# A change to a kernel

A Trainium2 kernel in Tile. Each change is traced through the code before it is run; then its result is given, and at the end why.

## The inputs

The reference program's inputs, by name, type and shape:

~~~text
L0_attn_x: float32 [16, 256, 128]
L0_attn_W_in: float32 [128, 256]
L0_attn_conv_x_w: float32 [4, 1, 128]
L0_attn_conv_x_b: float32 [128]
L0_attn_conv_z_w: float32 [4, 1, 128]
L0_attn_conv_z_b: float32 [128]
L0_attn_W_xdbl: float32 [128, 96]
L0_attn_W_dt: float32 [64, 128]
L0_attn_inv_dt: float32 [128]
L0_attn_D: float32 [128]
L0_attn_W_out: float32 [256, 128]
L0_attn_b_out: float32 [128]
L0_ffn_Wqkv: float32 [6, 128, 3072]
L0_ffn_q_scale: float32 [6, 64]
L0_ffn_k_scale: float32 [6, 64]
L0_ffn_Wo: float32 [6, 1024, 128]
L0_ffn_ln_g: float32 [6, 128]
L0_ffn_ln_b: float32 [6, 128]
L0_ffn_W1: float32 [6, 128, 682]
L0_ffn_b1: float32 [6, 682]
L0_ffn_W2: float32 [6, 341, 128]
L0_ffn_b2: float32 [6, 128]
~~~

## The kernel

This version passes the check below.

~~~python
from contextlib import ExitStack
import concourse.bass as bass
import concourse.tile as tile
from concourse import mybir
from concourse._compat import with_exitstack
from concourse.masks import make_identity
FP = mybir.dt.float32
BF = mybir.dt.bfloat16
I32 = mybir.dt.int32
AF = mybir.ActivationFunctionType
ALU = mybir.AluOpType
AX = mybir.AxisListType
B, L, DM = 16, 256, 128
NT = B * L
DEPTH = 6
H, DH, W = 16, 64, 32
NP = H // 2
DI = 341
CH = [(0, 128), (128, 128), (256, DI - 256)]
NS, DTR = 16, 64
G = 512
NG = NT // G
NB = L // 128
VW = DH + 1
@with_exitstack
def tile_kernel(ctx: ExitStack, tc: tile.TileContext, a, out):
    nc = tc.nc
    PSUM = bass.MemoryType.PSUM
    const = ctx.enter_context(tc.tile_pool(name="const", bufs=1))
    wts = ctx.enter_context(tc.tile_pool(name="wts", bufs=1))
    p = ctx.enter_context(tc.tile_pool(name="at", bufs=1))
    ff = ctx.enter_context(tc.tile_pool(name="ff", bufs=1))
    mb = ctx.enter_context(tc.tile_pool(name="mb", bufs=1))
    far = ctx.enter_context(tc.tile_pool(name="far", bufs=2, space=bass.MemoryType.DRAM))
    pst = ctx.enter_context(tc.tile_pool(name="pst", bufs=1, space=PSUM))
    psz = ctx.enter_context(tc.tile_pool(name="psz", bufs=2, space=PSUM))
    def pair(name, which):
        return pst.tile([128, 1024], FP, name=name, tag=which)
    def bank(name):
        return psz.tile([128, G], FP, name=name, tag="z")
    xT = const.tile([128, B, L + 1], FP, name="xT")
    nc.gpsimd.memset(xT[64:128, :, 0:1], 0.0)
    halves = ((slice(0, 64), 0), (slice(64, 128), 1))
    x_rows = a["x"].rearrange("(n p) d -> p n d", p=128)
    out_rows = out.rearrange("(n p) d -> p n d", p=128)
    ident = const.tile([128, 128], FP, name="ident")
    make_identity(nc, ident)
    mhalf = const.tile([128, 4], FP, name="mhalf")
    nc.gpsimd.memset(mhalf, -0.5)
    mask_f = p.tile([128, 3, 64], FP, name="mask_f")
    nc.gpsimd.dma_start(out=mask_f, in_=a["mask"])
    mask = const.tile([128, 3, 64], BF, name="mask")
    nc.vector.tensor_copy(mask, mask_f)
    ident_h = const.tile([128, 128], BF, name="ident_h")
    nc.vector.tensor_copy(ident_h, ident)
    rot = const.tile([128, NB, 4, DH], FP, name="rot")
    nc.gpsimd.dma_start(out=rot, in_=a["rot"])
    lnp = const.tile([128, 2, DEPTH], FP, name="lnp")
    nc.gpsimd.dma_start(out=lnp, in_=a["ln"])
    b1 = const.tile([128, DEPTH, 6], FP, name="b1")
    nc.gpsimd.dma_start(out=b1, in_=a["b1"])
    b2 = const.tile([128, DEPTH], FP, name="b2")
    nc.gpsimd.dma_start(out=b2, in_=a["b2"])
    w_in = const.tile([128, 2 * DM], FP, name="w_in")
    nc.gpsimd.dma_start(out=w_in, in_=a["W_in"])
    w_xd = const.tile([128, DTR + 2 * NS], FP, name="w_xd")
    nc.gpsimd.dma_start(out=w_xd, in_=a["W_xdbl"])
    w_dt = const.tile([DTR, DM], FP, name="w_dt")
    nc.gpsimd.dma_start(out=w_dt, in_=a["W_dt"])
    w_out = const.tile([128, 2, DM], FP, name="w_out")
    nc.gpsimd.dma_start(out=w_out, in_=a["W_out"].rearrange("(c p) m -> p c m", p=128))
    mp = const.tile([128, 13], FP, name="mp")
    nc.gpsimd.dma_start(out=mp, in_=a["mp"])
    wqkv_of, wo_of, ffw_of, tab_of = {}, {}, {}, {}
    def load_wqkv(layer, i):
        w = wts.tile([128, H * DH], FP, name=f"wqkv{i}")
        nc.sync.dma_start(out=w, in_=a["Wqkv"][layer, :, i * 1024 : (i + 1) * 1024])
        wqkv_of[layer, i] = w
    def load_wo(layer):
        wo = wts.tile([128, NP, DM], FP, name="wo", bufs=2)
        nc.sync.dma_start(out=wo, in_=a["Wo"][layer].rearrange("(c p) m -> p c m", p=128))
        wo_of[layer] = wo
    def load_ffn_weights(layer):
        w1 = wts.tile([128, 2 * DI], FP, name="w1")
        nc.sync.dma_start(out=w1, in_=a["W1"][layer])
        w2 = wts.tile([128, 3, DM], FP, name="w2")
        for c, (c0, n) in enumerate(CH):
            nc.sync.dma_start(out=w2[0:n, c, :], in_=a["W2"][layer, c0 : c0 + n, :])
        ffw_of[layer] = w1, w2
    def load_tab(layer):
        qks = wts.tile([128, 4 * DH], FP, name="qks", bufs=2)
        nc.gpsimd.dma_start(out=qks, in_=a["qks"][layer].partition_broadcast(128))
        tab = wts.tile([128, NB, 4 * DH], FP, name="tab", bufs=2)
        nc.vector.tensor_tensor(
            tab,
            rot.rearrange("p n f d -> p n (f d)"),
            qks.unsqueeze(1).to_broadcast([128, NB, 4 * DH]),
            ALU.mult,
        )
        tab_of[layer] = tab
    def bn_rows(pool, mv, xt, which):
        for i in which:
            st = pool.tile([128, 6], FP, name="st", bufs=2)
            nc.vector.bn_stats(st, xt[:, i, :])
            nc.vector.bn_aggr(mv[:, i, :], st)
    def row_rstd(pool, mv):
        rstd = pool.tile([128, 4], FP, name="rstd", bufs=2)
        nc.vector.tensor_scalar_add(rstd, mv[:, :, 1], 1e-5)
        nc.gpsimd.tensor_tensor(rstd, rstd, mhalf, ALU.pow)
        return rstd
    def row_stats(pool, xt):
        mv = pool.tile([128, 4, 2], FP, name="mv", bufs=2)
        bn_rows(pool, mv, xt, range(4))
        return mv, row_rstd(pool, mv)
    def normed(pool, to, xt, mv, rstd):
        shift = pool.tile([128, 4], FP, name="shift", bufs=2)
        nc.vector.scalar_tensor_tensor(shift, mv[:, :, 0], -1.0, rstd, ALU.mult, ALU.mult)
        for i in range(4):
            nc.scalar.activation(
                to[:, i, :], xt[:, i, :], AF.Identity,
                bias=shift[:, i : i + 1], scale=rstd[:, i : i + 1],
            )
    def turned(xt, name):
        pt = bank(name)
        for i in range(4):
            nc.tensor.transpose(pt[:, i * 128 : (i + 1) * 128], xt[:, i, :], ident)
        return pt
    def load_rows(pool, g, name, tag=None):
        xt = pool.tile([128, 4, DM], FP, name=name, tag=tag or name)
        nc.sync.dma_start(out=xt, in_=x_rows[:, 4 * g : 4 * g + 4, :])
        return xt
    def first_norm(g):
        xt = load_rows(ff, g, "xt")
        normed(ff, xt, xt, *row_stats(ff, xt))
        pt = turned(xt, "pt1")
        for hh, o in halves:
            nc.scalar.copy(
                xT[hh, 2 * g : 2 * g + 2, o : o + L], pt[hh].rearrange("p (s t) -> p s t", s=2)
            )
    s_of = {}
    def before_scan(g, to):
        xt = load_rows(mb, g, "xt_", "pad")
        yield
        mv = mb.tile([128, 4, 2], FP, name="mv", bufs=2)
        bn_rows(mb, mv, xt, range(2))
        yield
        bn_rows(mb, mv, xt, range(2, 4))
        stats = mv, row_rstd(mb, mv)
        yield
        normed(mb, xt, xt, *stats)
        yield
        pt = turned(xt, "pt1")
        xg = mb.tile([128, G], FP, name="xg", tag="q")
        nc.scalar.copy(xg, pt)
        yield
        cvs = []
        for half in range(2):
            pz = bank("pz")
            nc.tensor.matmul(
                pz, w_in[:, half * 128 : (half + 1) * 128], xg, start=True, stop=True
            )
            pad = mb.tile([128, 2, L + 3], FP, name="pad", tag="pad")
            nc.gpsimd.memset(pad[:, :, 0:1], 0.0)
            nc.gpsimd.memset(pad[:, :, L + 1 : L + 3], 0.0)
            nc.scalar.copy(pad[:, :, 1 : L + 1], pz.rearrange("p (s t) -> p s t", s=2))
            yield
            cv = mb.tile([128, 2, L], FP, name=f"cv{half}")
            k0 = 5 * half
            nc.vector.tensor_scalar(
                cv, pad[:, :, 0:L], mp[:, k0 : k0 + 1], mp[:, k0 + 4 : k0 + 5],
                ALU.mult, ALU.add,
            )
            for k in range(1, 4):
                nc.vector.scalar_tensor_tensor(
                    cv, pad[:, :, k : k + L], mp[:, k0 + k : k0 + k + 1], cv,
                    ALU.mult, ALU.add,
                )
                if k == 1:
                    yield
            cvs.append(cv.rearrange("p s t -> p (s t)"))
            yield
        for cv in cvs:
            nc.scalar.activation(cv, cv, AF.Silu)
        u, z = cvs
        to["z"] = far.tile([128, G], FP, name="z")
        nc.sync.dma_start(out=to["z"], in_=z)
        yield
        pl = bank("pl")
        nc.tensor.matmul(pl[0 : DTR + 2 * NS], w_xd, u, start=True, stop=True)
        low = mb.tile([DTR + 2 * NS, G], FP, name="low", tag="w")
        nc.scalar.copy(low, pl[0 : DTR + 2 * NS])
        rows = to["rows"] = far.tile([2, NS, G], FP, name="rows")
        nc.sync.dma_start(
            out=rows.rearrange("r n t -> (r n) t"), in_=low[DTR : DTR + 2 * NS]
        )
        yield
        pd = bank("pd")
        nc.tensor.matmul(pd, w_dt, low[0:DTR], start=True, stop=True)
        delta = v = mb.tile([128, G], FP, name="v", bufs=2)
        nc.vector.tensor_scalar(v, pd, mp[:, 10:11], mp[:, 10:11], ALU.add, ALU.add)
        e = mb.tile([128, G], FP, name="e")
        nc.scalar.activation(e, v, AF.Abs)
        nc.scalar.activation(e, e, AF.Exp, scale=-1.0)
        yield
        w = mb.tile([128, G], FP, name="w", tag="w")
        nc.vector.tensor_scalar_add(w, e, 2.0)
        nc.vector.reciprocal(w[:, 0:L], w[:, 0:L])
        yield
        nc.vector.reciprocal(w[:, L:G], w[:, L:G])
        nc.gpsimd.tensor_tensor(w, w, e, ALU.mult)
        w2_ = e
        nc.gpsimd.tensor_tensor(w2_, w, w, ALU.mult)
        yield
        q = mb.tile([128, G], FP, name="q", tag="q")
        nc.vector.tensor_scalar_mul(q, w2_, 1.0 / 17.0)
        for k in range(7, 0, -1):
            nc.vector.scalar_tensor_tensor(q, q, 1.0 / (2 * k + 1), w2_, ALU.add, ALU.mult)
            if k in (5, 3):
                yield
        yield
        nc.vector.scalar_tensor_tensor(q, q, 1.0, w, ALU.add, ALU.mult)
        nc.vector.tensor_scalar_max(v, v, 0.0)
        nc.vector.scalar_tensor_tensor(delta, q, 2.0, v, ALU.mult, ALU.add)
        yield
        du = mb.tile([128, G], FP, name="du", bufs=2)
        nc.vector.tensor_tensor(du, delta, u, ALU.mult)
        nc.gpsimd.memset(delta[:, L : L + 1], 1e30)
        y = mb.tile([128, G], FP, name="y", bufs=2)
        nc.vector.tensor_scalar_mul(y, u, mp[:, 11:12])
        to.update(delta=delta, du=du, y=y)
        yield
    def states(g, of):
        rows, delta, du, y = of["rows"], of["delta"], of["du"], of["y"]
        bc, dA, hs = {}, {}, {}
        for n in range(-2, NS + 1):
            if n + 2 < NS:
                bc[n + 2] = mb.tile([128, 2, G], FP, name="bc", bufs=3)
                nc.sync.dma_start(out=bc[n + 2], in_=rows[:, n + 2, :].partition_broadcast(128))
            if 0 <= n - 1:
                nc.gpsimd.tensor_tensor(hs[n - 1], bc[n - 1][:, 1, :], hs[n - 1], ALU.mult)
                nc.gpsimd.tensor_tensor(y, y, hs[n - 1], ALU.add)
            if 0 <= n < NS:
                hs[n] = mb.tile([128, G], FP, name="hs", bufs=2)
                nc.vector.tensor_tensor_scan(
                    hs[n], dA[n], bc[n][:, 0, :], 0.0, ALU.mult, ALU.add
                )
            if 0 <= n + 1 < NS:
                dA[n + 1] = mb.tile([128, G], FP, name="dA", bufs=2)
                nc.scalar.activation(dA[n + 1], delta, AF.Exp, scale=-float(n + 2))
                nc.gpsimd.tensor_tensor(
                    bc[n + 1][:, 0, :], bc[n + 1][:, 0, :], du, ALU.mult
                )
            if n == NS - 1:
                z = of["zt"] = mb.tile([128, G], FP, name="z", tag="pad")
                nc.sync.dma_start(out=z, in_=of["z"])
            yield
        po = bank("po")
        nc.tensor.matmul(po, w_out[:, 0, :], y, start=True, stop=False)
        nc.tensor.matmul(po, w_out[:, 1, :], of["zt"], start=False, stop=True)
        nc.scalar.activation(y, po, AF.Identity, bias=mp[:, 12:13])
        s_of[g] = far.tile([128, G], FP, name="s", bufs=NG)
        nc.sync.dma_start(out=s_of[g], in_=y)
        yield
    def feed_forward(layer, g):
        if g == 0:
            load_ffn_weights(layer)
        w1, w2 = ffw_of[layer]
        yield
        yield
        pt = bank("pt1")
        for i in range(4):
            c0 = (i % NB) * 128
            nc.tensor.transpose(
                pt[:, i * 128 : (i + 1) * 128], xT[:, 2 * g + i // NB, c0 : c0 + 128], ident
            )
        pt = pt.rearrange("p (n d) -> p n d", n=4)
        stats = row_stats(ff, pt)
        yield
        xt = ff.tile([128, 4, DM], FP, name="xt")
        normed(ff, xt, pt, *stats)
        yield
        yield
        pt = turned(xt, "pt1")
        xn = ff.tile([128, G], FP, name="xn")
        nc.scalar.activation(
            xn, pt, AF.Identity,
            bias=lnp[:, 1, layer : layer + 1], scale=lnp[:, 0, layer : layer + 1],
        )
        yield
        yield
        yield
        u = ff.tile([128, 3, G], FP, name="u")
        for c, (c0, n) in enumerate(CH):
            ph = pair("ph", "cab"[c])
            for i in range(2):
                nc.tensor.matmul(
                    ph[0:n, i * G : (i + 1) * G],
                    w1[:, i * DI + c0 : i * DI + c0 + n],
                    xn,
                    start=True,
                    stop=True,
                )
            gl = ff.tile([128, G], FP, name="gl", bufs=2)
            nc.scalar.activation(
                gl[0:n], ph[0:n, G : 2 * G], AF.Gelu, bias=b1[0:n, layer, 3 + c : 4 + c]
            )
            nc.vector.scalar_tensor_tensor(
                u[0:n, c, :],
                ph[0:n, 0:G],
                b1[0:n, layer, c : c + 1],
                gl[0:n],
                ALU.add,
                ALU.mult,
            )
        yield
        yield
        po = bank("po")
        for c, (c0, n) in enumerate(CH):
            nc.tensor.matmul(po, w2[0:n, c, :], u[0:n, c, :], start=(c == 0), stop=(c == 2))
        for hh, o in halves:
            res = xT[hh, 2 * g : 2 * g + 2, o : o + L]
            nc.vector.scalar_tensor_tensor(
                res,
                po[hh].rearrange("p (s t) -> p s t", s=2),
                b2[hh, layer : layer + 1],
                res,
                ALU.add,
                ALU.add,
            )
        if layer == DEPTH - 1:
            ending.append(g)
        yield
    def end(g):
        xr = load_rows(ff, g, "xr")
        sT = ff.tile([128, G], FP, name="sT")
        nc.sync.dma_start(out=sT, in_=s_of[g])
        sg = ff.tile([128, 2, L], FP, name="xn")
        for hh, o in halves:
            nc.scalar.activation(sg[hh], xT[hh, 2 * g : 2 * g + 2, o : o + L], AF.Silu)
        sg = sg.rearrange("p s t -> p (s t)")
        nc.vector.tensor_tensor(sg, sg, sT, ALU.mult)
        pt = bank("pt1")
        for i in range(4):
            cc = slice(i * 128, (i + 1) * 128)
            nc.tensor.transpose(pt[:, cc], sg[:, cc], ident)
        nc.vector.tensor_tensor(xr, pt.rearrange("p (n d) -> p n d", n=4), xr, ALU.add)
        nc.sync.dma_start(out=out_rows[:, 4 * g : 4 * g + 4, :], in_=xr)
    BL = B * NB
    blocks = [dict(layer=n // BL, s=n % BL // NB, blk=n % NB) for n in range(DEPTH * BL)]
    vts = [const.tile([128, 2, NP, VW], FP, name=f"vt{i}") for i in range(NB)]
    v2s = [const.tile([128, 4, NP * VW], FP, name=f"v2{i}") for i in range(NB)]
    kTs = [const.tile([128, NP, W + L], FP, name=f"kT{i}") for i in range(2)]
    for t in vts:
        nc.gpsimd.memset(t[:, :, :, DH : DH + 1], 1.0)
    for o in (0, 64):
        nc.gpsimd.memset(v2s[0][o : o + W, 0, :], 0.0)
    for t in kTs:
        nc.gpsimd.memset(t[:, :, 0:W], 0.0)
    def product(n, i, pq):
        b = blocks[n]
        layer, s, blk = b["layer"], b["s"], b["blk"]
        if n % BL == 0:
            load_wqkv(layer, i)
        wq = wqkv_of[layer, i]
        xb = xT[:, s, blk * 128 : (blk + 1) * 128]
        for c in range(2):
            cc = slice(c * 512, (c + 1) * 512)
            nc.tensor.matmul(pq[:, cc], xb, wq[:, cc], start=True, stop=True)
        return pq
    def project(n, i):
        pq = blocks[n]["pq"] = product(n, i, pair("pq", "b"))
        sq = p.tile([128, 1024], FP, name="sq", bufs=2)
        nc.scalar.activation(sq, pq, AF.Square)
        blocks[n]["sq"] = sq
    def rotate(n, i):
        b = blocks[n]
        blk, pq = b["blk"], b["pq"]
        tab = tab_of[b["layer"]]
        cos = tab[:, blk, 2 * i * DH : (2 * i + 1) * DH]
        sin = tab[:, blk, (2 * i + 1) * DH : (2 * i + 2) * DH]
        t1 = p.tile([128, 1024], FP, name="t1", bufs=4)
        nc.vector.tensor_tensor(
            t1.rearrange("p (h d) -> p h d", h=H),
            pq.rearrange("p (h d) -> p h d", h=H),
            cos.unsqueeze(1).to_broadcast([128, H, DH]),
            ALU.mult,
        )
        t2 = p.tile([128, 1024], FP, name="t2")
        nc.vector.tensor_tensor(
            t2.rearrange("p (h f d) -> p h f d", h=H, f=2),
            pq.rearrange("p (h f d) -> p h f d", h=H, f=2)[:, :, ::-1, :],
            sin.rearrange("p (f d) -> p f d", f=2)
            .unsqueeze(1)
            .to_broadcast([128, H, 2, DH // 2]),
            ALU.mult,
        )
        nc.gpsimd.tensor_tensor(t1, t1, t2, ALU.add)
        b.setdefault("qk", []).append(t1)
    def values(n):
        b = blocks[n]
        blk = b["blk"]
        pq = product(n, 2, pair("pq", "c"))
        vt = vts[blk]
        nc.scalar.copy(
            vt[:, :, :, 0:DH].rearrange("p r c d -> p c r d"),
            pq.rearrange("p (c r d) -> p c r d", c=NP, r=2),
        )
        vt = vt.rearrange("p r c d -> p r (c d)")
        v2 = v2s[blk]
        for r in range(2):
            o = r * 64
            if blk:
                before = vts[blk - 1].rearrange("p r c d -> p r (c d)")
                nc.sync.dma_start(out=v2[o : o + W, 0, :], in_=before[96:128, r, :])
            nc.sync.dma_start(out=v2[o + W : o + 64, 0, :], in_=vt[0:W, r, :])
            for j in range(1, 4):
                nc.sync.dma_start(
                    out=v2[o : o + 64, j, :], in_=vt[W * (j - 1) : W * (j + 1), r, :]
                )
    def lengths(n, i):
        b = blocks[n]
        if i == 0:
            b["ss"] = p.tile([128, 2 * H], FP, name="ss", bufs=2)
        nc.vector.tensor_reduce(
            b["ss"][:, i * H : (i + 1) * H],
            b["sq"].rearrange("p (h d) -> p h d", h=H),
            AX.X,
            ALU.add,
        )
    def scale(n):
        b = blocks[n]
        ss = b["ss"]
        nc.vector.tensor_scalar_max(ss, ss, 1e-24)
        y = p.tile([128, 2 * H], FP, name="y", bufs=2)
        yi = y.bitcast(I32)
        nc.vector.tensor_scalar(yi, ss.bitcast(I32), 1, None, ALU.logical_shift_right)
        nc.vector.tensor_scalar(yi, yi, -1.0, float(0x5F3759DF), ALU.mult, ALU.add)
        nc.gpsimd.tensor_scalar(ss, ss, -0.5, None, ALU.mult)
        t = p.tile([128, 2 * H], FP, name="t", bufs=2)
        for _ in range(3):
            nc.gpsimd.tensor_tensor(t, y, y, ALU.mult)
            nc.gpsimd.tensor_tensor(t, t, ss, ALU.mult)
            nc.gpsimd.tensor_scalar(t, t, 1.5, None, ALU.add)
            nc.gpsimd.tensor_tensor(y, y, t, ALU.mult)
        for i in range(2):
            t3 = b["qk"][i].rearrange("p (h d) -> p h d", h=H)
            nc.gpsimd.tensor_tensor(
                t3,
                t3,
                y[:, i * H : (i + 1) * H].unsqueeze(2).to_broadcast([128, H, DH]),
                ALU.mult,
            )
    def transposed(to, of, pt):
        for c in range(NP):
            cc = slice(c * 128, (c + 1) * 128)
            nc.tensor.transpose(pt[:, cc], of[:, cc], ident)
        nc.scalar.copy(to, pt.rearrange("p (c t) -> p c t", c=NP))
    def turn(n):
        b = blocks[n]
        blk = b["blk"]
        kT = b["kT"] = kTs[b["s"] % 2]
        qT = b["qT"] = p.tile([128, NP, 128], FP, name="qT")
        transposed(qT, b["qk"][0], pair("pt", "c"))
        transposed(kT[:, :, W + blk * 128 : W + (blk + 1) * 128], b["qk"][1], pair("pt", "a"))
    def score(n):
        b = blocks[n]
        blk, qT, kT = b["blk"], b["qT"], b["kT"]
        pscore = pair("pscore", "c")
        sc4 = pscore.rearrange("p (r c k) -> p r c k", r=2, c=NP)
        for j in range(4):
            for r in range(2):
                jj, ii = slice(j * W, (j + 1) * W), slice((j + r) % 4 * W, ((j + r) % 4 + 1) * W)
                nc.tensor.matmul(
                    sc4[jj, r],
                    ident_h[ii, ii],
                    mask[ii, r if blk == 0 else 2, :].unsqueeze(1).to_broadcast([W, NP, 64]),
                    start=True,
                    stop=False,
                    skip_group_check=True,
                )
        for c in range(NP):
            for j in range(4):
                jj = slice(j * W, (j + 1) * W)
                k0 = blk * 128 + j * W
                for r in range(2):
                    rr = slice(r * 64, (r + 1) * 64)
                    nc.tensor.matmul(
                        sc4[jj, r, c, :],
                        qT[rr, c, jj],
                        kT[rr, c, k0 : k0 + 64],
                        start=False,
                        stop=True,
                        skip_group_check=True,
                    )
        top = p.tile([128, 2, NP], FP, name="top", bufs=2)
        nc.vector.tensor_reduce(
            top.rearrange("p r c -> p (r c)"),
            pscore.rearrange("p (h k) -> p h k", h=H),
            AX.X,
            ALU.max,
        )
        at = b["at"] = p.tile([128, 1024], FP, name="at")
        nc.vector.tensor_tensor(
            at.rearrange("p (c r k) -> p r c k", c=NP, r=2),
            sc4,
            top.unsqueeze(3).to_broadcast([128, 2, NP, 64]),
            ALU.subtract,
        )
    def soften(n):
        at = blocks[n]["at"]
        nc.scalar.activation(at, at, AF.Exp)
    def turn_weights(n):
        b = blocks[n]
        b["aT"] = p.tile([128, NP, 128], FP, name="aT")
        transposed(b["aT"], b["at"], pair("pt", "a"))
    def attend(n):
        b = blocks[n]
        aT, v2 = b["aT"], v2s[b["blk"]]
        b["pav"] = pair("pav", "a").rearrange("p (r x) -> p r x", r=2)[:, :, 0 : 7 * VW]
        b["pav"] = b["pav"].rearrange("p r (c d) -> p r c d", c=7)
        b["pav7"] = [bank("pav7") for r in range(2)]
        for c in (7, 0, 1, 2, 3, 4, 5, 6):
            for j in range(4):
                jj = slice(j * W, (j + 1) * W)
                for r in range(2):
                    rr = slice(r * 64, (r + 1) * 64)
                    nc.tensor.matmul(
                        b["pav7"][r][jj, 0:VW] if c == 7 else b["pav"][jj, r, c, :],
                        aT[rr, c, jj],
                        v2[rr, j, c * VW : (c + 1) * VW],
                        start=True,
                        stop=True,
                    )
    def divide(n):
        b = blocks[n]
        o = b["o"] = p.tile([128, 1024], FP, name="o")
        o4 = o.rearrange("p (c r d) -> p r c d", c=NP, r=2)
        den = p.tile([128, 2, NP], FP, name="den", bufs=2)
        for r in range(2):
            last = b["pav7"][r]
            nc.vector.reciprocal(den[:, r, 7:8], last[:, DH : DH + 1])
            nc.scalar.activation(o4[:, r, 7, :], last[:, 0:DH], AF.Copy, scale=den[:, r, 7:8])
        nc.vector.reciprocal(den[:, :, 0:7].unsqueeze(3), b["pav"][:, :, :, DH : DH + 1])
        nc.vector.tensor_tensor(
            o4[:, :, 0:7, :],
            b["pav"][:, :, :, 0:DH],
            den[:, :, 0:7].unsqueeze(3).to_broadcast([128, 2, 7, DH]),
            ALU.mult,
        )
    def turn_out(n):
        b = blocks[n]
        b["oT"] = p.tile([128, NP, 128], FP, name="oT")
        transposed(b["oT"], b["o"], pair("pt", "a"))
    def close(n):
        b = blocks[n]
        wo = wo_of[b["layer"]]
        pw = bank("pw")
        for c in range(NP):
            nc.tensor.matmul(
                pw[:, 0:128],
                wo[:, c, :],
                b["oT"][:, c, :],
                start=(c == 0),
                stop=(c == NP - 1),
            )
        t0 = b["blk"] * 128
        for hh, o in halves:
            res = xT[hh, b["s"], t0 + o : t0 + o + 128]
            nc.vector.tensor_tensor(res, pw[hh, 0:128], res, ALU.add)
        blocks[n] = None
    feeds, ending = [], []
    def branch():
        to = {}
        for _ in before_scan(0, to):
            yield
        for g in range(NG):
            of, to = to, {}
            two = [states(g, of), before_scan(g + 1, to) if g + 1 < NG else iter(())]
            for _ in range(21):
                for one in two:
                    next(one, None)
                    yield
    scan = branch()
    def feed():
        if feeds:
            try:
                next(feeds[0])
            except StopIteration:
                feeds.pop(0)
    last = DEPTH * BL - 1
    with tc.manual_schedule():
        load_tab(0)
        load_wo(0)
        for g in range(2):
            first_norm(g)
        for n in range(-3, last + 1):
            if 0 <= n + 3 <= 5:
                first_norm(n + 5)
            def do(step, ahead, *args):
                if 0 <= n + ahead <= last:
                    step(n + ahead, *args)
            if n % BL == BL // 2 and n // BL + 1 < DEPTH:
                load_tab(n // BL + 1)
                load_wo(n // BL + 1)
            feed()
            do(lengths, 2, 1)
            do(scale, 2)
            do(turn_weights, 0)
            do(score, 1)
            do(project, 3, 0)
            do(soften, 1)
            do(rotate, 3, 0)
            do(attend, 0)
            do(divide, 0)
            do(lengths, 3, 0)
            do(values, 1)
            next(scan, None)
            feed()
            do(project, 3, 1)
            do(rotate, 3, 1)
            do(turn_out, 0)
            do(turn, 2)
            feed()
            next(scan, None)
            do(close, 0)
            if ending:
                end(ending.pop(0))
            if n >= 0 and n % 4 == 3:
                feeds.append(feed_forward(n // BL, n % BL // 4))
        for _ in scan:
            pass
        while feeds:
            feed()
        for g in ending:
            end(g)
def _constants():
    import numpy as np
    f = np.float32
    row, key = np.arange(128)[:, None] % W, np.arange(64)[None, :]
    seen = (key >= row) & (key <= row + W)
    first = seen & ((np.arange(128)[:, None] >= W) | (key >= W))
    mask = np.stack([first, np.roll(first, W, 0), seen], 1)
    mask = np.where(mask, f(0), f(-1e30)).astype(f)
    half = np.arange(0, DH, 2, dtype=f)
    inv_freq = f(1) / f(10000) ** (half / f(DH))
    t = np.arange(L, dtype=f)
    freqs = t[:, None] * inv_freq[None, :]
    freqs = np.concatenate([freqs, freqs], -1)
    base = (half + f(0.4 * DH)) / f(1.4 * DH)
    power = (t - f(L // 2)) / f(W // 2)
    scale = base[None, :] ** power[:, None]
    scale = np.concatenate([scale, scale], -1)
    cos, sin = np.cos(freqs), np.sin(freqs)
    sin = np.concatenate([-sin[:, : DH // 2], sin[:, DH // 2 :]], -1)
    inv = f(1) / scale
    inv = f(8) * inv
    rot = np.stack([cos * scale, sin * scale, cos * inv, sin * inv], 1).astype(f)
    rot = rot.reshape(NB, 128, 4, DH).transpose(1, 0, 2, 3)
    return np.ascontiguousarray(mask), np.ascontiguousarray(rot)
def _laid_out(i):
    import numpy as np
    def n(name):
        return np.asarray(i[name])
    mask, rot = _constants()
    qs, ks = n("L0_ffn_q_scale"), n("L0_ffn_k_scale")
    def halves_swapped(s):
        return np.concatenate([s[:, DH // 2 :], s[:, : DH // 2]], -1)
    b1 = np.zeros((128, DEPTH, 6), np.float32)
    for part in range(2):
        for c, (c0, m) in enumerate(CH):
            at = part * DI + c0
            b1[:m, :, 3 * part + c] = n("L0_ffn_b1")[:, at : at + m].T
    mp = [n("L0_attn_conv_x_w")[:, 0, :].T, n("L0_attn_conv_x_b")[:, None]]
    mp += [n("L0_attn_conv_z_w")[:, 0, :].T, n("L0_attn_conv_z_b")[:, None]]
    mp += [n(f"L0_attn_{k}")[:, None] for k in ("inv_dt", "D", "b_out")]
    arrays = {
        "x": n("L0_attn_x").reshape(NT, DM),
        "W_in": n("L0_attn_W_in"),
        "W_xdbl": n("L0_attn_W_xdbl"),
        "W_dt": n("L0_attn_W_dt"),
        "W_out": n("L0_attn_W_out"),
        "mp": np.concatenate(mp, 1),
        "Wqkv": n("L0_ffn_Wqkv"),
        "Wo": n("L0_ffn_Wo"),
        "W1": n("L0_ffn_W1"),
        "W2": n("L0_ffn_W2"),
        "qks": np.concatenate([qs, halves_swapped(qs), ks, halves_swapped(ks)], 1),
        "ln": np.stack([n("L0_ffn_ln_g").T, n("L0_ffn_ln_b").T], 1),
        "b1": b1,
        "b2": n("L0_ffn_b2").T,
        "mask": mask,
        "rot": rot,
    }
    return {k: np.ascontiguousarray(v) for k, v in arrays.items()}
def kernel(**inputs):
    import concourse.bacc as bacc
    from concourse.bass_utils import run_bass_kernel_spmd as run
    nc = bacc.Bacc("TRN2", target_bir_lowering=False, num_devices=1)
    arrays = _laid_out(inputs)
    aps = {
        k: nc.dram_tensor(f"in_{k}", v.shape, mybir.dt.from_np(v.dtype), kind="ExternalInput").ap()
        for k, v in arrays.items()
    }
    out = nc.dram_tensor("out", (NT, DM), FP, kind="ExternalOutput").ap()
    with tile.TileContext(nc) as tc:
        tile_kernel(tc, aps, out)
    r = run(nc, [{f"in_{k}": v for k, v in arrays.items()}], core_ids=[0])
    return r.results[0]["out"].reshape(B, L, DM)
~~~

## The check

Each version is built for the chip and then run in the instruction-level simulator with its race detector on. The run must end, and the outputs must be finite and agree with the reference within bounds. A version can fail by a data race, a semaphore race, a deadlock, NaN or inf, wrong values, a read of memory that it has not written, or a refusal by the build. The simulator fills memory that was never written with NaN and refuses most reads of bytes that still belong to an earlier tile. Tile gives a tile its slot at its first write; tiles of one tag take their slots in the order in which the code first writes them, while other ready work may be reordered; a deadlock over slots is found when the kernel is built.

## Change 1, to the kernel above

~~~diff
--- before.py
+++ after.py
@@ -47,35 +47,58 @@
     make_identity(nc, ident)
     mhalf = const.tile([128, 4], FP, name="mhalf")
     nc.gpsimd.memset(mhalf, -0.5)
-    mask_f = p.tile([128, 3, 64], FP, name="mask_f")
-    nc.gpsimd.dma_start(out=mask_f, in_=a["mask"])
-    mask = const.tile([128, 3, 64], BF, name="mask")
-    nc.vector.tensor_copy(mask, mask_f)
-    ident_h = const.tile([128, 128], BF, name="ident_h")
-    nc.vector.tensor_copy(ident_h, ident)
-    rot = const.tile([128, NB, 4, DH], FP, name="rot")
-    nc.gpsimd.dma_start(out=rot, in_=a["rot"])
-    lnp = const.tile([128, 2, DEPTH], FP, name="lnp")
-    nc.gpsimd.dma_start(out=lnp, in_=a["ln"])
-    b1 = const.tile([128, DEPTH, 6], FP, name="b1")
-    nc.gpsimd.dma_start(out=b1, in_=a["b1"])
-    b2 = const.tile([128, DEPTH], FP, name="b2")
-    nc.gpsimd.dma_start(out=b2, in_=a["b2"])
-    w_in = const.tile([128, 2 * DM], FP, name="w_in")
-    nc.gpsimd.dma_start(out=w_in, in_=a["W_in"])
-    w_xd = const.tile([128, DTR + 2 * NS], FP, name="w_xd")
-    nc.gpsimd.dma_start(out=w_xd, in_=a["W_xdbl"])
-    w_dt = const.tile([DTR, DM], FP, name="w_dt")
-    nc.gpsimd.dma_start(out=w_dt, in_=a["W_dt"])
-    w_out = const.tile([128, 2, DM], FP, name="w_out")
-    nc.gpsimd.dma_start(out=w_out, in_=a["W_out"].rearrange("(c p) m -> p c m", p=128))
-    mp = const.tile([128, 13], FP, name="mp")
-    nc.gpsimd.dma_start(out=mp, in_=a["mp"])
-    wqkv_of, wo_of, ffw_of, tab_of = {}, {}, {}, {}
+    def load_rows(pool, g, name, tag=None):
+        xt = pool.tile([128, 4, DM], FP, name=name, tag=tag or name)
+        nc.sync.dma_start(out=xt, in_=x_rows[:, 4 * g : 4 * g + 4, :])
+        return xt
+    wqkv_of, wo_of, ffw_of, qks_of, tab_of = {}, {}, {}, {}, {}
     def load_wqkv(layer, i):
-        w = wts.tile([128, H * DH], FP, name=f"wqkv{i}")
+        w = wts.tile([128, H * DH], FP, name="wqkv", bufs=4)
         nc.sync.dma_start(out=w, in_=a["Wqkv"][layer, :, i * 1024 : (i + 1) * 1024])
         wqkv_of[layer, i] = w
+    def load_qks(layer):
+        qks = wts.tile([128, 4 * DH], FP, name="qks")
+        nc.sync.dma_start(out=qks, in_=a["qks"][layer].partition_broadcast(128))
+        qks_of[layer] = qks
+    first_rows = [load_rows(ff, 0, "xt")]
+    load_wqkv(0, 0)
+    first_rows.append(load_rows(ff, 1, "xn"))
+    load_wqkv(0, 1)
+    load_qks(0)
+    rot = const.tile([128, NB, 4, DH], FP, name="rot")
+    nc.scalar.dma_start(out=rot, in_=a["rot"])
+    mask_f = ff.tile([128, 3, 64], FP, name="mask_f", tag="gl", bufs=2)
+    nc.scalar.dma_start(out=mask_f, in_=a["mask"])
+    mp = const.tile([128, 5], FP, name="mp")
+    w_in = ff.tile([128, 2 * DM], FP, name="w_in", tag="gl", bufs=2)
+    taps = p.tile([128, 4, 2 * DM], FP, name="taps", tag="o")
+    w_xd = const.tile([128, DTR + 2 * NS], FP, name="w_xd")
+    w_dt = const.tile([DTR, DM], FP, name="w_dt")
+    w_out = const.tile([128, 2, DM], FP, name="w_out")
+    lnp = const.tile([128, 2, DEPTH], FP, name="lnp")
+    b1 = const.tile([128, DEPTH, 6], FP, name="b1")
+    b2 = const.tile([128, DEPTH], FP, name="b2")
+    for to, what in (
+        (taps, a["taps"].partition_broadcast(128)),
+        (w_in, a["W_in"]),
+        (mp, a["mp"]),
+        (w_xd, a["W_xdbl"]),
+        (w_dt, a["W_dt"]),
+        (w_out, a["W_out"].rearrange("(c p) m -> p c m", p=128)),
+        (lnp, a["ln"]),
+        (b1, a["b1"]),
+        (b2, a["b2"]),
+    ):
+        nc.scalar.dma_start(out=to, in_=what)
+    mask = const.tile([128, 3, 64], BF, name="mask")
+    ident_h = const.tile([128, 128], BF, name="ident_h")
+    w_conv = const.tile([128, 4, 2 * DM], FP, name="w_conv")
+    def make_constants():
+        nc.vector.tensor_copy(ident_h, ident)
+        nc.vector.tensor_copy(mask, mask_f)
+        nc.vector.tensor_tensor(
+            w_conv, taps, w_in.unsqueeze(1).to_broadcast([128, 4, 2 * DM]), ALU.mult
+        )
     def load_wo(layer):
         wo = wts.tile([128, NP, DM], FP, name="wo", bufs=2)
         nc.sync.dma_start(out=wo, in_=a["Wo"][layer].rearrange("(c p) m -> p c m", p=128))
@@ -87,14 +110,12 @@
         for c, (c0, n) in enumerate(CH):
             nc.sync.dma_start(out=w2[0:n, c, :], in_=a["W2"][layer, c0 : c0 + n, :])
         ffw_of[layer] = w1, w2
-    def load_tab(layer):
-        qks = wts.tile([128, 4 * DH], FP, name="qks", bufs=2)
-        nc.gpsimd.dma_start(out=qks, in_=a["qks"][layer].partition_broadcast(128))
+    def make_tab(layer):
         tab = wts.tile([128, NB, 4 * DH], FP, name="tab", bufs=2)
         nc.vector.tensor_tensor(
             tab,
             rot.rearrange("p n f d -> p n (f d)"),
-            qks.unsqueeze(1).to_broadcast([128, NB, 4 * DH]),
+            qks_of[layer].unsqueeze(1).to_broadcast([128, NB, 4 * DH]),
             ALU.mult,
         )
         tab_of[layer] = tab
@@ -105,79 +126,63 @@
             nc.vector.bn_aggr(mv[:, i, :], st)
     def row_rstd(pool, mv):
         rstd = pool.tile([128, 4], FP, name="rstd", bufs=2)
-        nc.vector.tensor_scalar_add(rstd, mv[:, :, 1], 1e-5)
+        nc.gpsimd.tensor_scalar(rstd, mv[:, :, 1], 1e-5, None, ALU.add)
         nc.gpsimd.tensor_tensor(rstd, rstd, mhalf, ALU.pow)
         return rstd
     def row_stats(pool, xt):
         mv = pool.tile([128, 4, 2], FP, name="mv", bufs=2)
         bn_rows(pool, mv, xt, range(4))
         return mv, row_rstd(pool, mv)
-    def normed(pool, to, xt, mv, rstd):
-        shift = pool.tile([128, 4], FP, name="shift", bufs=2)
-        nc.vector.scalar_tensor_tensor(shift, mv[:, :, 0], -1.0, rstd, ALU.mult, ALU.mult)
+    def normed(to, xt, mv, rstd):
         for i in range(4):
-            nc.scalar.activation(
-                to[:, i, :], xt[:, i, :], AF.Identity,
-                bias=shift[:, i : i + 1], scale=rstd[:, i : i + 1],
+            nc.vector.tensor_scalar(
+                to[:, i, :], xt[:, i, :], mv[:, i, 0:1], rstd[:, i : i + 1],
+                ALU.subtract, ALU.mult,
             )
     def turned(xt, name):
         pt = bank(name)
         for i in range(4):
             nc.tensor.transpose(pt[:, i * 128 : (i + 1) * 128], xt[:, i, :], ident)
         return pt
-    def load_rows(pool, g, name, tag=None):
-        xt = pool.tile([128, 4, DM], FP, name=name, tag=tag or name)
-        nc.sync.dma_start(out=xt, in_=x_rows[:, 4 * g : 4 * g + 4, :])
-        return xt
+    xn_of = {}
     def first_norm(g):
-        xt = load_rows(ff, g, "xt")
-        normed(ff, xt, xt, *row_stats(ff, xt))
+        if len(first_rows) <= g:
+            first_rows.append(load_rows(ff, g, ("xt", "xn")[g % 2]))
+        xt = first_rows[g]
+        yield
+        stats = row_stats(ff, xt)
+        yield
+        normed(xt, xt, *stats)
         pt = turned(xt, "pt1")
+        xn_of[g] = far.tile([128, G], FP, name="xn", bufs=NG)
         for hh, o in halves:
-            nc.scalar.copy(
-                xT[hh, 2 * g : 2 * g + 2, o : o + L], pt[hh].rearrange("p (s t) -> p s t", s=2)
-            )
+            at = xT[hh, 2 * g : 2 * g + 2, o : o + L]
+            nc.scalar.copy(at, pt[hh].rearrange("p (s t) -> p s t", s=2))
+            nc.sync.dma_start(out=xn_of[g][hh].rearrange("p (s t) -> p s t", s=2), in_=at)
+        yield
     s_of = {}
     def before_scan(g, to):
-        xt = load_rows(mb, g, "xt_", "pad")
-        yield
-        mv = mb.tile([128, 4, 2], FP, name="mv", bufs=2)
-        bn_rows(mb, mv, xt, range(2))
-        yield
-        bn_rows(mb, mv, xt, range(2, 4))
-        stats = mv, row_rstd(mb, mv)
-        yield
-        normed(mb, xt, xt, *stats)
-        yield
-        pt = turned(xt, "pt1")
-        xg = mb.tile([128, G], FP, name="xg", tag="q")
-        nc.scalar.copy(xg, pt)
+        pad = mb.tile([128, 2, L + 3], FP, name="pad", tag="pad")
+        nc.gpsimd.memset(pad[:, :, 0:1], 0.0)
+        nc.gpsimd.memset(pad[:, :, L + 1 : L + 3], 0.0)
+        nc.sync.dma_start(
+            out=pad[:, :, 1 : L + 1], in_=xn_of[g].rearrange("p (s t) -> p s t", s=2)
+        )
         yield
         cvs = []
         for half in range(2):
             pz = bank("pz")
-            nc.tensor.matmul(
-                pz, w_in[:, half * 128 : (half + 1) * 128], xg, start=True, stop=True
-            )
-            pad = mb.tile([128, 2, L + 3], FP, name="pad", tag="pad")
-            nc.gpsimd.memset(pad[:, :, 0:1], 0.0)
-            nc.gpsimd.memset(pad[:, :, L + 1 : L + 3], 0.0)
-            nc.scalar.copy(pad[:, :, 1 : L + 1], pz.rearrange("p (s t) -> p s t", s=2))
-            yield
-            cv = mb.tile([128, 2, L], FP, name=f"cv{half}")
-            k0 = 5 * half
-            nc.vector.tensor_scalar(
-                cv, pad[:, :, 0:L], mp[:, k0 : k0 + 1], mp[:, k0 + 4 : k0 + 5],
-                ALU.mult, ALU.add,
-            )
-            for k in range(1, 4):
-                nc.vector.scalar_tensor_tensor(
-                    cv, pad[:, :, k : k + L], mp[:, k0 + k : k0 + k + 1], cv,
-                    ALU.mult, ALU.add,
+            for k in range(4):
+                nc.tensor.matmul(
+                    pz.rearrange("p (s t) -> p s t", s=2),
+                    w_conv[:, k, half * 128 : (half + 1) * 128],
+                    pad[:, :, k : k + L],
+                    start=(k == 0),
+                    stop=(k == 3),
                 )
-                if k == 1:
-                    yield
-            cvs.append(cv.rearrange("p s t -> p (s t)"))
+            cv = mb.tile([128, G], FP, name=f"cv{half}")
+            nc.scalar.activation(cv, pz, AF.Identity, bias=mp[:, half : half + 1])
+            cvs.append(cv)
             yield
         for cv in cvs:
             nc.scalar.activation(cv, cv, AF.Silu)
@@ -197,8 +202,8 @@
         pd = bank("pd")
         nc.tensor.matmul(pd, w_dt, low[0:DTR], start=True, stop=True)
         delta = v = mb.tile([128, G], FP, name="v", bufs=2)
-        nc.vector.tensor_scalar(v, pd, mp[:, 10:11], mp[:, 10:11], ALU.add, ALU.add)
-        e = mb.tile([128, G], FP, name="e")
+        nc.vector.tensor_scalar(v, pd, mp[:, 2:3], mp[:, 2:3], ALU.add, ALU.add)
+        e = mb.tile([128, G], FP, name="e", tag="cv1")
         nc.scalar.activation(e, v, AF.Abs)
         nc.scalar.activation(e, e, AF.Exp, scale=-1.0)
         yield
@@ -226,7 +231,7 @@
         nc.vector.tensor_tensor(du, delta, u, ALU.mult)
         nc.gpsimd.memset(delta[:, L : L + 1], 1e30)
         y = mb.tile([128, G], FP, name="y", bufs=2)
-        nc.vector.tensor_scalar_mul(y, u, mp[:, 11:12])
+        nc.vector.tensor_scalar_mul(y, u, mp[:, 3:4])
         to.update(delta=delta, du=du, y=y)
         yield
     def states(g, of):
@@ -257,7 +262,7 @@
         po = bank("po")
         nc.tensor.matmul(po, w_out[:, 0, :], y, start=True, stop=False)
         nc.tensor.matmul(po, w_out[:, 1, :], of["zt"], start=False, stop=True)
-        nc.scalar.activation(y, po, AF.Identity, bias=mp[:, 12:13])
+        nc.scalar.activation(y, po, AF.Identity, bias=mp[:, 4:5])
         s_of[g] = far.tile([128, G], FP, name="s", bufs=NG)
         nc.sync.dma_start(out=s_of[g], in_=y)
         yield
@@ -277,7 +282,7 @@
         stats = row_stats(ff, pt)
         yield
         xt = ff.tile([128, 4, DM], FP, name="xt")
-        normed(ff, xt, pt, *stats)
+        normed(xt, pt, *stats)
         yield
         yield
         pt = turned(xt, "pt1")
@@ -331,8 +336,8 @@
             ending.append(g)
         yield
     def end(g):
-        xr = load_rows(ff, g, "xr")
-        sT = ff.tile([128, G], FP, name="sT")
+        xr = load_rows(ff, g, "xr", "xt")
+        sT = ff.tile([128, G], FP, name="sT", tag="gl", bufs=2)
         nc.sync.dma_start(out=sT, in_=s_of[g])
         sg = ff.tile([128, 2, L], FP, name="xn")
         for hh, o in halves:
@@ -359,16 +364,16 @@
     def product(n, i, pq):
         b = blocks[n]
         layer, s, blk = b["layer"], b["s"], b["blk"]
-        if n % BL == 0:
-            load_wqkv(layer, i)
         wq = wqkv_of[layer, i]
         xb = xT[:, s, blk * 128 : (blk + 1) * 128]
         for c in range(2):
             cc = slice(c * 512, (c + 1) * 512)
             nc.tensor.matmul(pq[:, cc], xb, wq[:, cc], start=True, stop=True)
+        if n % BL == BL - 1 and i < 2 and layer + 1 < DEPTH:
+            load_wqkv(layer + 1, i + 1)
         return pq
     def project(n, i):
-        pq = blocks[n]["pq"] = product(n, i, pair("pq", "b"))
+        pq = blocks[n]["pq"] = product(n, i, pair("pq", "b" if i == 0 or n >= 3 else "a"))
         sq = p.tile([128, 1024], FP, name="sq", bufs=2)
         nc.scalar.activation(sq, pq, AF.Square)
         blocks[n]["sq"] = sq
@@ -378,7 +383,7 @@
         tab = tab_of[b["layer"]]
         cos = tab[:, blk, 2 * i * DH : (2 * i + 1) * DH]
         sin = tab[:, blk, (2 * i + 1) * DH : (2 * i + 2) * DH]
-        t1 = p.tile([128, 1024], FP, name="t1", bufs=4)
+        t1 = p.tile([128, 1024], FP, name="t1", bufs=6)
         nc.vector.tensor_tensor(
             t1.rearrange("p (h d) -> p h d", h=H),
             pq.rearrange("p (h d) -> p h d", h=H),
@@ -420,34 +425,37 @@
     def lengths(n, i):
         b = blocks[n]
         if i == 0:
-            b["ss"] = p.tile([128, 2 * H], FP, name="ss", bufs=2)
+            b["ss"] = blocks[n - 1]["ss"] if n % 2 else p.tile([128, 4 * H], FP, name="ss", bufs=2)
+        j = 2 * (n % 2) + i
         nc.vector.tensor_reduce(
-            b["ss"][:, i * H : (i + 1) * H],
+            b["ss"][:, j * H : (j + 1) * H],
             b["sq"].rearrange("p (h d) -> p h d", h=H),
             AX.X,
             ALU.add,
         )
-    def scale(n):
-        b = blocks[n]
-        ss = b["ss"]
+    def invert(n):
+        ss = blocks[n]["ss"]
         nc.vector.tensor_scalar_max(ss, ss, 1e-24)
-        y = p.tile([128, 2 * H], FP, name="y", bufs=2)
+        y = p.tile([128, 4 * H], FP, name="y", bufs=2)
         yi = y.bitcast(I32)
         nc.vector.tensor_scalar(yi, ss.bitcast(I32), 1, None, ALU.logical_shift_right)
         nc.vector.tensor_scalar(yi, yi, -1.0, float(0x5F3759DF), ALU.mult, ALU.add)
-        nc.gpsimd.tensor_scalar(ss, ss, -0.5, None, ALU.mult)
-        t = p.tile([128, 2 * H], FP, name="t", bufs=2)
+        t = p.tile([128, 4 * H], FP, name="t", bufs=2)
         for _ in range(3):
             nc.gpsimd.tensor_tensor(t, y, y, ALU.mult)
             nc.gpsimd.tensor_tensor(t, t, ss, ALU.mult)
-            nc.gpsimd.tensor_scalar(t, t, 1.5, None, ALU.add)
+            nc.gpsimd.tensor_scalar(t, t, -0.5, 1.5, ALU.mult, ALU.add)
             nc.gpsimd.tensor_tensor(y, y, t, ALU.mult)
+        blocks[n - 1]["inv"] = blocks[n]["inv"] = y
+    def scale(n):
+        b = blocks[n]
         for i in range(2):
+            j = 2 * (n % 2) + i
             t3 = b["qk"][i].rearrange("p (h d) -> p h d", h=H)
             nc.gpsimd.tensor_tensor(
                 t3,
                 t3,
-                y[:, i * H : (i + 1) * H].unsqueeze(2).to_broadcast([128, H, DH]),
+                b["inv"][:, j * H : (j + 1) * H].unsqueeze(2).to_broadcast([128, H, DH]),
                 ALU.mult,
             )
     def transposed(to, of, pt):
@@ -549,25 +557,28 @@
         )
     def turn_out(n):
         b = blocks[n]
-        b["oT"] = p.tile([128, NP, 128], FP, name="oT")
-        transposed(b["oT"], b["o"], pair("pt", "a"))
+        if b["blk"] == 0:
+            b["oT"] = p.tile([128, NP, L], FP, name="oT")
+        else:
+            b["oT"] = blocks[n - 1]["oT"]
+        t0 = b["blk"] * 128
+        transposed(b["oT"][:, :, t0 : t0 + 128], b["o"], pair("pt", "a"))
     def close(n):
         b = blocks[n]
         wo = wo_of[b["layer"]]
         pw = bank("pw")
         for c in range(NP):
             nc.tensor.matmul(
-                pw[:, 0:128],
+                pw[:, 0:L],
                 wo[:, c, :],
                 b["oT"][:, c, :],
                 start=(c == 0),
                 stop=(c == NP - 1),
             )
-        t0 = b["blk"] * 128
         for hh, o in halves:
-            res = xT[hh, b["s"], t0 + o : t0 + o + 128]
-            nc.vector.tensor_tensor(res, pw[hh, 0:128], res, ALU.add)
-        blocks[n] = None
+            res = xT[hh, b["s"], o : o + L]
+            nc.vector.tensor_tensor(res, pw[hh, 0:L], res, ALU.add)
+        blocks[n - 1] = blocks[n] = None
     feeds, ending = [], []
     def branch():
         to = {}
@@ -576,7 +587,7 @@
         for g in range(NG):
             of, to = to, {}
             two = [states(g, of), before_scan(g + 1, to) if g + 1 < NG else iter(())]
-            for _ in range(21):
+            for _ in range(NS + 4):
                 for one in two:
                     next(one, None)
                     yield
@@ -589,40 +600,54 @@
                 feeds.pop(0)
     last = DEPTH * BL - 1
     with tc.manual_schedule():
-        load_tab(0)
+        norms = [first_norm(0), first_norm(1)]
+        for _ in range(3):
+            next(norms[0])
+        make_constants()
+        make_tab(0)
+        load_wqkv(0, 2)
         load_wo(0)
-        for g in range(2):
-            first_norm(g)
-        for n in range(-3, last + 1):
-            if 0 <= n + 3 <= 5:
-                first_norm(n + 5)
+        for n in range(-4, last + 1):
+            for g in range(2, NG):
+                if n == g - 6:
+                    norms.append(first_norm(g))
             def do(step, ahead, *args):
                 if 0 <= n + ahead <= last:
                     step(n + ahead, *args)
-            if n % BL == BL // 2 and n // BL + 1 < DEPTH:
-                load_tab(n // BL + 1)
-                load_wo(n // BL + 1)
+            layer = n // BL + 1
+            if 0 < layer < DEPTH:
+                if n % BL == BL // 2:
+                    load_wqkv(layer, 0)
+                    load_wo(layer)
+                    load_qks(layer)
+                elif n % BL == BL // 2 + 4:
+                    make_tab(layer)
             feed()
-            do(lengths, 2, 1)
+            do(lengths, 3, 1)
+            if n % 2 == 0:
+                do(invert, 3)
             do(scale, 2)
             do(turn_weights, 0)
             do(score, 1)
-            do(project, 3, 0)
+            do(project, 4, 0)
             do(soften, 1)
-            do(rotate, 3, 0)
+            do(rotate, 4, 0)
+            for one in norms[1:]:
+                next(one, None)
             do(attend, 0)
             do(divide, 0)
-            do(lengths, 3, 0)
+            do(lengths, 4, 0)
             do(values, 1)
             next(scan, None)
             feed()
-            do(project, 3, 1)
-            do(rotate, 3, 1)
+            do(project, 4, 1)
+            do(rotate, 4, 1)
             do(turn_out, 0)
             do(turn, 2)
             feed()
             next(scan, None)
-            do(close, 0)
+            if n % 2:
+                do(close, 0)
             if ending:
                 end(ending.pop(0))
             if n >= 0 and n % 4 == 3:
@@ -670,15 +695,15 @@
         for c, (c0, m) in enumerate(CH):
             at = part * DI + c0
             b1[:m, :, 3 * part + c] = n("L0_ffn_b1")[:, at : at + m].T
-    mp = [n("L0_attn_conv_x_w")[:, 0, :].T, n("L0_attn_conv_x_b")[:, None]]
-    mp += [n("L0_attn_conv_z_w")[:, 0, :].T, n("L0_attn_conv_z_b")[:, None]]
-    mp += [n(f"L0_attn_{k}")[:, None] for k in ("inv_dt", "D", "b_out")]
+    taps = np.concatenate([n(f"L0_attn_conv_{k}_w")[:, 0, :] for k in "xz"], 1)
+    mp = [n(f"L0_attn_{k}")[:, None] for k in ("conv_x_b", "conv_z_b", "inv_dt", "D", "b_out")]
     arrays = {
         "x": n("L0_attn_x").reshape(NT, DM),
         "W_in": n("L0_attn_W_in"),
         "W_xdbl": n("L0_attn_W_xdbl"),
         "W_dt": n("L0_attn_W_dt"),
         "W_out": n("L0_attn_W_out"),
+        "taps": taps,
         "mp": np.concatenate(mp, 1),
         "Wqkv": n("L0_ffn_Wqkv"),
         "Wo": n("L0_ffn_Wo"),
@@ -695,7 +720,7 @@
 def kernel(**inputs):
     import concourse.bacc as bacc
     from concourse.bass_utils import run_bass_kernel_spmd as run
-    nc = bacc.Bacc("TRN2", target_bir_lowering=False, num_devices=1)
+    nc = bacc.Bacc("TRN2", target_bir_lowering=False, num_devices=1, dynamic_dma_scratch_size=1024)
     arrays = _laid_out(inputs)
     aps = {
         k: nc.dram_tensor(f"in_{k}", v.shape, mybir.dt.from_np(v.dtype), kind="ExternalInput").ap()
~~~

### Trace

1. Inventory, in diff order.
   - Setup: every gpsimd-queue load moves to sync or scalar. `mask_f` and `w_in` take ff tag "gl" and `taps` takes p tag "o". `w_conv` is new, and `wqkv` becomes one tag with 4 slots.
   - Tables: `load_tab` is split into `load_qks` (1 slot) and `make_tab`.
   - Norms: `normed` is one vector subtract/multiply. `first_norm` is a generator that stores to DRAM `xn_of[g]` (`bufs=NG`). Rows alternate between tags xt and xn.
   - Scan: the padded normalized x feeds four shifted matmuls. `e` takes tag "cv1", `mp` has 5 columns, and rounds go from 21 to 20.
   - End: `xr` takes tag "xt" and `sT` takes "gl".
   - Products: loads move into the last block, early i=1 projections use pair "a", and `t1` has 6 slots.
   - Lengths: `ss`, `y`, `t` cover two blocks, and `invert` is split from `scale`.
   - Output: `oT` spans 256 tokens and `close` runs on odd n.
   - Loop: it starts at -4 with projections 4 ahead. DMA scratch is 1024.

2. Does SBUF still fit? Bytes per partition, small tiles rounded to 32:
   - const: 16448+512+32+2048+32+384+512+1024+64+160+32+384+256+4096+8320+16640+18432 = 69376.
   - wts: 16384+1024+8192+2752+1536+4096 = 33984.
   - p: o 4096, sq 8192, t1 24576, t2 4096, ss/y/t 1536, qT 4096, top 128, at 4096, aT 4096, den 128, oT 8192 = 63232.
   - ff: 2048+2048+4096+6144+192 = 14528.
   - mb: 2080 + cv0, cv1, w, q 8192 + v, du, y 12288 + bc 12288 + hs, dA 8192 = 43040.
   - The total is 224160. The Trainium skill's SBUF page gives 224 KiB active, 229376 bytes. Less the 1024 scratch, about 228,200 remain and about 4,000 are spare.

3. Is 1024 of scratch enough for software descriptors? The page on DMA says only GpSimd-issued DMAs keep rings in that carveout. Every `nc.gpsimd.dma_start` of the old setup and of `load_tab` is gone, and `rows`, `bc`, `z` already used sync. No user of the ring remains.

4. Convolution algebra. The old `.T` pieces were [128,4], so each weight is (4,1,128) and `taps` is [4,256]. `w_conv[:,k,c] = taps[k,c]*w_in[:,c]`. The matmul over `pad[:, :, k:k+L]` yields the same tap on the same token, with zeros at column 0 and at 257, 258. The output is 2x256 = 512 fp32, one bank, and k=0 starts while k=3 stops. The biases are mp columns 0 and 1; columns 2, 3, 4 are inv_dt, D, b_out, matching every new index.

5. First rows. Before the loop group 0 runs three stages. At n=-4, f1 passes its first yield and f2 loads tag xt, whose group 0 reader has been emitted. At n=-3, f1 and f2 take stats, then f3 loads tag xn while group 1's rows are still needed by `normed` at n=-2. Can that block forever?

6. The f3 DMA holds the sync queue until group 1's transposes finish. What those need: vector ops through rotate(2,0), a z bank, `rstd` from gpsimd, and PE work through project(2,0). The sync transfers issued after f3 and before that point are only the scan's `z` store (scan step 4, n=-3). Nothing in the path reads it: `e`, which reuses cv1, comes at scan step 6, later in n=-2 than the norms. The `pad` load was issued at n=-4, ahead of f3. No cycle exists. `states` already has this shape: the `bc[n+2]` load precedes the last read of `bc[n-1]` with three slots.

7. Later norms: g=4 loads at n=-2 after f2's final stage in the same list; g=7 loads at n=1 and ends at n=3. Feed-forward starts at n=4. Group g reaches xT at n=g-4 (g>=2), while project(4g,0) runs at n=4g-4. Group 1 is written at -2 and read at 0. `mv` and `rstd` never need more than two.

8. Does the scan read DRAM before it is written? `xn_of[0]` is written before the loop. `before_scan` has 13 yields and `before_scan(1)` begins at scan step 15, n=3, after group 1 at -2. The reads are of a Tile DRAM tile, so both half-stores are waited for, and they capture xT before `close` alters it. `states` has 19+1 yields, exactly NS+4. All 333 steps end near n=162, and `end(0)` comes at n=167.

9. Tags in mb. `pad` is read by scan round 3, `zt` is allocated at round 18 and read at 20, and the next pad follows. `e` overwrites `z` only after its DMA read, and `u` lives in cv0.

10. wqkv: (0,0), (0,1), (0,2), then (1,0) at n=16 fill four slots. product(31,0) loads (1,1) into the slot of (0,0) after its last read; product(31,1) loads (1,2) likewise. project(32,*) at n=28 and values(32) at n=31 find their names. (2,0) at n=48 reuses (0,2), last read at n=30. `make_tab(1)` at n=20 precedes rotate(32) at n=28, and tab 2 at n=52 follows rotate(31).

11. Pair tile "a": project(0..2,1) is consumed by `rotate` at once, and turn(0) at n=-2 comes after. `t1`: blocks n+2, n+3, n+4 hold six before turn(n+2).

12. Inversion. At n=-2, lengths(1,1) completes four parts of `ss`, invert(1) sets `inv` for 0 and 1, and scale(0) follows. At n=-1, scale(1) uses it. The last is n=188, invert(191). `t*(-0.5)+1.5` with unscaled `ss` equals the old step. Odd blocks index j=2,3, within 4*16.

13. Output. Even n allocates `oT` and fills 0:128; odd n fills 128:256 and closes. Every column read is written. `feeds` for n%4==3 is appended after that close. Each feed has 12 calls, three per iteration. `pt` from call 3 (even n) stays live until call 4, and that gap no longer contains a `close`, so the z banks are under less pressure.

14. Operand legality: the vector `normed` has one PSUM tensor and two fp32 pointer scalars. gpsimd's `tensor_scalar` reads `mv` in SBUF. Then "gl": mask_f and w_in are read by `make_constants` before any `gl`, and `taps` before the first `o`. `end` takes xt, gl and xn after group g's last use and before the next group's.

15. Weighing: the riskiest access is f3's early load into tag xn, which waits for group 1's transposes. It closes because `first_norm`'s `normed`/`turned` depend on no later sync transfer. Space has about 4,000 bytes left. No fault was found, so a pass is forecast; the residual doubt is in builder rules not visible here.

Verdict before the run: it passes the check (chance of passing: 84 in 100).

### Result

The version passed the check. It also gave the right result on a Trainium2 chip.

## Why change 1 passed

A near version deadlocked:

~~~text
DeadlockException: Deadlock detected!
Tile xt_1863 (needed by I-1864, InstTensorScalarPtr from kernel.py::138) is waiting for a slot of tag 'xt' (without tag= or offset=, a tile's tag is its name) of pool 'ff' (bufs=1); all of that tag's slots are held by xt_1693.
Tile pav7_1988 (needed by I-1990, InstMatmult from kernel.py::535) is waiting for a slot of tag 'z' of pool 'psz' (bufs=2); all of that tag's slots are held by pav7_1987, pt1_1835.
If the tiles on a line above must be live at the same time, raise bufs= for their tag or give some of them another tag.
  line 730, in kernel: with tile.TileContext(nc) as tc:
~~~

From that version to this one:

~~~diff
--- before.py
+++ after.py
@@ -610,5 +610,5 @@
         for n in range(-4, last + 1):
             for g in range(2, NG):
-                if n == 3 * g - 8:
+                if n == g - 6:
                     norms.append(first_norm(g))
             def do(step, ahead, *args):
~~~

The easiest place to break was tag `xt` of pool `ff`, one slot, shared by `first_norm` for even g and by `feed_forward`. A slot frees only after its holder's last access, here a read. The code writes a group's load, statistics and `normed`/`turned` in three successive iterations.

With `if n == g - 6:`, g=6 loads at n=0 and is finished with `xt` at n=2; g=7 finishes with `xn` at n=3. The first `feed_forward` is appended at n=3 and first writes its own `xt` in its fourth call, at n=5.

With `if n == 3 * g - 8:`, g=4 loads `xt` at n=4 and its transposes come at n=6. The feed-forward `normed` at n=5 asks for that slot first. The statistics and `normed` that would release it stand behind it in the vector order. The message names this wait: xt_1863, needed by an InstTensorScalarPtr, with xt_1693 holding the slot. Those are likely the feed-forward tile and group 4's rows.

The second wait follows: pt1_1835, likely the feed-forward transposes that the blocked `normed` reads, keeps a `z` bank, so pav7_1988 gets none.

The deciding rule, slot at first write and release after the last access (here a read), with the vector order pinned by `tc.manual_schedule`, comes from the stated Tile rules, the message and the code; the iteration numbers come from the code.

The trace in hindsight. The forecast was right. Step 7 decided it: "g=7 loads at n=1 and ends at n=3. Feed-forward starts at n=4" is the separation that the near version loses, though the step does not say that both users share the one `xt` slot. Step 15 ranked another spot, the early load of group 3 into `xn`, as riskiest; its closure in step 6 also holds.

The recounts agree: 224160 bytes used and about 4,000 spare, 13 and 20 yields, 333 scan steps ending at n=162, 12 calls per feed-forward.

The result settles the doubt over unseen builder rules and space, and the chip run gave the right result with the 1024 scratch size.

To carry over. When a prologue generator spread over loop iterations shares a one-slot tag with a later pipeline stage, compute for every group the iteration of its last read and compare it with the iteration of the other user's first write. A user written between a tile's load and its readers can close a cycle through an in-order engine.
